# A change to a kernel

A Trainium2 kernel in raw Bass. Each change is traced through the code before it is run; then its result is given, and at the end why.

## The inputs

From the reference program:

~~~python
kernel_name = 'mk_xattn_ffn_d1_seqx_r4_c5d6ed'
~~~

The reference program's inputs, by name, type and shape:

~~~text
x: float32 [4, 512, 256]
ctx_1024: float32 [4, 512, 256]
L0_xattn_wq: float32 [256, 256]
L0_xattn_bq: float32 [256]
L0_xattn_wk: float32 [256, 256]
L0_xattn_bk: float32 [256]
L0_xattn_wv: float32 [256, 256]
L0_xattn_bv: float32 [256]
L0_xattn_wo: float32 [256, 256]
L0_xattn_bo: float32 [256]
L0_ffn_positions: int32 [256]
L0_ffn_theta: float32 [32]
L0_ffn_gamma1: float32 [256]
L0_ffn_gamma2: float32 [256]
L0_ffn_q_w: float32 [256, 1024]
L0_ffn_q_b: float32 [1024]
L0_ffn_k_w: float32 [256, 1024]
L0_ffn_k_b: float32 [1024]
L0_ffn_v_w: float32 [256, 1024]
L0_ffn_v_b: float32 [1024]
L0_ffn_o_w: float32 [1024, 256]
L0_ffn_o_b: float32 [256]
L0_ffn_router_w: float32 [256, 31]
L0_ffn_router_b: float32 [31]
L0_ffn_sh_w1: float32 [256, 256]
L0_ffn_sh_b1: float32 [256]
L0_ffn_sh_w2: float32 [256, 256]
L0_ffn_sh_b2: float32 [256]
L0_ffn_re_w1: float32 [31, 256, 256]
L0_ffn_re_b1: float32 [31, 256]
L0_ffn_re_w2: float32 [31, 256, 256]
L0_ffn_re_b2: float32 [31, 256]
~~~

## The kernel

This version passes the check below. Parts that the changes do not touch are left out, as marked.

~~~python
from contextlib import ExitStack
import numpy as np
import concourse.bass as bass
from concourse import mybir
from concourse.alu_op_type import AluOpType as ALU
F32 = mybir.dt.float32
F32R = mybir.dt.float32r
BF16 = mybir.dt.bfloat16
I32 = mybir.dt.int32
U32 = mybir.dt.uint32
ACT = mybir.ActivationFunctionType
AX = mybir.AxisListType
P = 128
B, S, D = 4, 512, 256
TOK = B * S
TILES = TOK // P
SB = S // P
DC = D // P
H = 16
D1 = D // H
D2 = 64
W2 = H * D2
QUADS = B * H // 4
E = 31
TOPK = 3
FF = 256
# ... lines 27 to 37 left out
KCOL = [0, 512, 1024, 896]
KLEN = [S - P * kb for kb in range(SB)]
PCOLS = sum(KLEN)
# ... lines 41 to 48 left out
    def sb(self, name, shape, dt=F32):
        return self.stack.enter_context(self.nc.sbuf_tensor(f"{self.tag}_{name}", shape, dt))
    def ps(self, name, cols=512):
        return self.stack.enter_context(self.nc.psum_tensor(f"{self.tag}_{name}", [P, cols], F32))
    def sem(self, name):
        self.sems.append(self.nc.alloc_semaphore(f"{self.tag}_{name}"))
        return self.sems[-1]
def interleaved(x):
    return x.rearrange("t d n -> d t n")
def make_identities(nc, c):
    a = Alloc(nc, "const")
    c.ident = c.sb("ident", [P, P])
    c.ident_r = c.sb("ident_r", [P, P], F32R)
    c.mask_qk = c.sb("mask_qk", [P, S])
    with a.stack:
        filled, shaped, turned = a.sem("filled"), a.sem("shaped"), a.sem("turned")
        block = a.stack.enter_context(nc.Block())
        @block.gpsimd
        def _(pool):
            pool.memset(c.ident[:, :], 0.0).then_inc(filled, 1)
            pool.memset(c.mask_qk[:, :], 0.0).then_inc(filled, 1)
# ... lines 70 to 75 left out
        def _(dve):
            dve.wait_ge(shaped, 1)
            dve.tensor_scalar(c.ident_r[:, :], c.ident[:, :], -1.0, None, ALU.mult).then_inc(turned, 1)
            dve.wait_ge(turned, 1)
            dve.wait_ge(shaped, 2)
def project1(nc, c, t):
    a = Alloc(nc, "p1")
    with a.stack:
# ... lines 84 to 94 left out
        qb = [a.ps(f"qb{i}") for i in range(2)]
# ... lines 96 to 105 left out
        counted, turned, theta_in, reduced, sine = (a.sem(n) for n in ("counted", "turned", "theta_in", "reduced", "sine"))
        theta, angle, whole, turn = a.sb("theta", [P, 1]), a.sb("angle", [P, S]), a.sb("whole", [P, S]), a.sb("turn", [P, 2, S])
# ... lines 108 to 121 left out
        def _(sp):
# ... lines 123 to 131 left out
            for u in range(4 * B):
# ... lines 133 to 135 left out
                for n, src in enumerate((high, low, high) if is_q else (high, high, low)):
                    sp.dma_start(dst[n], src[:, u % 4, :].bitcast(F32)).then_inc(stack_out[u % 4], 16)
# ... lines 138 to 146 left out
        def _(act):
# ... lines 148 to 151 left out
            act.dma_start(bv[:, :], t["L0_xattn_bv"].to_broadcast([P, D])).then_inc(w_in, 16)
            act.wait_ge(w_in, 16 * 6)
            act.activation(bq4[:, :], bq[:, :], ACT.Copy, scale=SCALE).then_inc(bq_scaled, 1)
            def turned_ctx(b):
                for k in range(DC):
                    n = DC * b + k
                    act.wait_ge(c_turned, n + 1)
                    act.activation(cT[:, k, S * b:S * b + S], tb[n % 2][:, :], ACT.Copy).then_inc(c_copied, 1)
            def unit(u):
# ... lines 161 to 166 left out
                act.activation(full[:, u % 4, :], qb[u % 2][:, :], ACT.Identity,
                               bias=(bq4 if is_q else bk)[:, m:m + 1], scale=SCALE if is_q else 1.0).then_inc(qk_full, 1)
# ... lines 169 to 181 left out
            for n, table in enumerate((c.sin, c.cos)):
                act.wait_ge(reduced, n + 1)
                act.activation(table[:, :], turn[:, n, :], ACT.Sin).then_inc(sine, 1)
# ... lines 185 to 188 left out
        def _(pe):
            def turn(src, banks, b, copied, turned):
                for k in range(DC):
                    n = DC * b + k
                    if n >= 2:
                        pe.wait_ge(copied, n - 1)
                    for s in range(SB):
                        mm = pe.transpose(banks[n % 2][:, P * s:P * s + P], src[:, SB * b + s, P * k:P * k + P],
                                          c.ident[:, :])
                    mm.then_inc(turned, 1)
# ... lines 199 to 234 left out
        def _(dve):
            def angles():
                dve.wait_ge(counted, 1)
                dve.tensor_copy(angle[:, :], count[:, :]).then_inc(turned, 1)
                dve.wait_ge(theta_in, 64)
                dve.wait_ge(turned, 1)
                dve.tensor_scalar(angle[:, :], angle[:, :], theta[:, 0:1], None, ALU.mult).then_inc(turned, 1)
                dve.wait_ge(turned, 2)
                n = 2
                for i, quarter in enumerate((0.0, 0.25)):
# ... lines 245 to 255 left out
                    for s in steps:
                        s().then_inc(turned, 1)
                        n += 1
                        dve.wait_ge(turned, n)
                    dve.tensor_scalar(tr, tr, -PI_BELOW, None, ALU.max).then_inc(reduced, 1)
            def norm(b):
# ... lines 262 to 270 left out
                dve.reciprocal(rstd[:, 2, tiles], rstd[:, 1, tiles]).then_inc(norm_step, 1)
                dve.wait_ge(norm_step, 2 * b + 2)
                for i in range(SB * b, SB * b + SB):
                    dve.tensor_scalar(xl[:, i, :], x[:, i, :], mv[:, i, 0:1], rstd[:, 2, i:i + 1],
                                      ALU.subtract, ALU.mult).then_inc(xl_ready, 1)
# ... lines 276 to 305 left out
def attention1(nc, c, t):
    a = Alloc(nc, "a1")
    HEADS = B * H
# ... lines 309 to 312 left out
    with a.stack:
        qm, km, zero = c.qm1, c.km1, c.zero
        vals = a.sb("vals", [P, 2, SB, 4, 32])
        probs = a.sb("probs", [P, 8, PCOLS])
# ... lines 317 to 319 left out
        sc = [a.ps(f"sc{i}") for i in range(3)]
# ... lines 321 to 326 left out
        scored, reduced, turned, row_set, st_done, exp_done, masked = (a.sem(n) for n in (
            "scored", "reduced", "turned", "row_set", "st_done", "exp_done", "masked"))
        pv_done, o_copied, first_in, inverted = (a.sem(n) for n in ("pv_done", "o_copied", "first_in", "inverted"))
        block = a.stack.enter_context(nc.Block())
        def ge(eng, sem, it, per_pass, const):
            if not isinstance(it, int):
                assert PEELED * per_pass + const > 0
                eng.wait_ge(sem, per_pass * it + const)
            elif per_pass * it + const > 0:
                eng.wait_ge(sem, per_pass * it + const)
# ... lines 337 to 347 left out
        def _(sp):
            def load_stacks(it, j):
                for r in range(4 * j, 4 * j + 4):
                    ge(sp, st_done, it, 24, 3 * (r - 8) + 3)
                    head = slice(D1 * r, D1 * r + D1)
                    sp.dma_start(qm[0:SP1, r, :].bitcast(F32), interleaved(t["qs1"][it][:, head, :])).then_inc(loaded[r], 16)
                    sp.dma_start(km[0:SP1, r, :].bitcast(F32), interleaved(t["ks1"][it][:, head, :])).then_inc(loaded[r], 16)
                    sp.dma_start(qm[KR:KR + 1, r, :].bitcast(F32), zero[:, :]).then_inc(loaded[r], 16)
            def load_values(it, j):
                ge(sp, pv_done, it, 8, 4 * j - 4)
                src = t["vs1"][2 * it + j].rearrange("(kb p) d -> p kb d", p=P)
                sp.dma_start(vals[:, j % 2, :, :, :].rearrange("p kb h d -> p kb (h d)"), src).then_inc(v_loaded[j % 2], 16)
# ... lines 360 to 362 left out
            def next_stage():
                for sl in range(2):
                    sp.wait_ge(stored[sl], 16 * SB // 2)
                for m in range(DC):
                    heads = t["o1"][2 * m:2 * m + 2].rearrange("q h d n -> (q h) d n")
                    sp.dma_start(c.rT[:, 0, m, :], heads[:, D1:D1 + 1, :].to_broadcast([8, D1, S])).then_inc(first_in, 16)
                    sp.dma_start(c.oT[:, 0, m, :], heads[:, 0:D1, :]).then_inc(first_in, 16)
                sp.dma_start(c.wo[:, :, :], t["L0_xattn_wo"].rearrange("(k p) n -> p k n", p=P)).then_inc(c.small_in, 16)
                sp.dma_start(c.bo[:, :], t["L0_xattn_bo"].to_broadcast([P, D])).then_inc(c.small_in, 16)
                sp.dma_start(c.g1[:, :], t["L0_ffn_gamma1"].to_broadcast([P, D])).then_inc(c.small_in, 16)
# ... lines 373 to 403 left out
        def _(pool):
            def select(cols):
                pool.nop(nofuse=True)
                return pool.affine_select(out=cols, in_=cols, compare_op=ALU.is_ge, fill=0.0, base=0,
                                          pattern=[[0, cols.shape[1]], [1, P]], channel_multiplier=-1)
            def step(it, r):
                if there(it, r - 2):
                    h = r - 2
                    for n, (lo, hi) in enumerate(((0, P), (S, S + P), (KCOL[3], KCOL[2] + P))):
                        ge(pool, exp_done, it, 24, 3 * h + n + 1)
                        select(probs[:, h % 8, lo:hi].rearrange("p (b n) -> p b n", n=P)).then_inc(masked, 1)
            steps(pool, step, HEADS + 1)
            for m in range(DC):
                pool.wait_ge(inverted, m + 1)
                pool.tensor_tensor(c.oT[:, 0, m, :], c.oT[:, 0, m, :], c.rT[:, 0, m, :], ALU.mult).then_inc(c.o_scaled, 1)
        @block.tensor
        def _(pe):
            def score(out, sl, qb, n):
                return pe.matmul(out, qm[:, sl, P * qb:P * qb + P], km[:, sl, 0:n], start=True, stop=True)
            def shifted(sl, kb):
                return pe.matmul(st[:, KCOL[kb]:KCOL[kb] + KLEN[kb]], km[:, sl, P * kb:P * kb + P], qm[:, sl, P * kb:S],
                                 start=True, stop=True)
            def values(n, kb):
                for hq in range(4):
                    mm = pe.matmul(ob[32 * hq:32 * hq + 32, P * kb:S], vals[:, n % 2, kb, hq, :],
                                   probs[:, (4 * n + hq) % 8, KCOL[kb]:KCOL[kb] + KLEN[kb]],
                                   start=(kb == 0), stop=(kb == 3), tile_position=(0, 32 * hq))
                return mm
            def step(it, r):
                new, old, mid, late = there(it, r), there(it, r - 2), there(it, r - 1), there(it, r - 6)
                h, sl, osl = r - 2, r % 8, (r - 2) % 8
                if new:
                    pe.wait_ge(loaded[r], 16 * NLOAD * (it + 1))
                    ge(pe, reduced, it, 24, 3 * r - 2)
                    score(sc[0][:, :], sl, 3, S).then_inc(scored, 1)
                    ge(pe, reduced, it, 24, 3 * r - 1)
                    score(sc[2][:, 0:2 * P], sl, 1, 2 * P).then_inc(scored, 1)
                if old:
                    ge(pe, row_set, it, 8, r - 1)
                    ge(pe, exp_done, it, 24, 3 * (h - 1) + 1)
                    shifted(osl, 0).then_inc(st_done, 1)
                    ge(pe, exp_done, it, 24, 3 * (h - 1) + 2)
                    shifted(osl, 1)
                if late:
# ... lines 448 to 451 left out
                    if j == 0:
                        ge(pe, o_copied, it, 2, n)
                if old:
                    shifted(osl, 3).then_inc(st_done, 1)
                if late:
                    values(n, j).then_inc(pv_done, 1)
                if mid:
                    ge(pe, reduced, it, 24, 3 * (r - 1) + 3)
                    ge(pe, row_set, it, 8, r - 1)
                    for qb in range(SB):
                        mm = pe.matmul(mrow[0:1, P * qb:P * qb + P], mxr[:, (r - 1) % 2, qb:qb + 1], c.ident_r[:, :],
                                       start=True, stop=True)
                    mm.then_inc(turned, 1)
                if new:
                    ge(pe, reduced, it, 24, 3 * r)
                    score(sc[1][:, 0:3 * P], sl, 2, 3 * P)
                    score(sc[1][:, 3 * P:S], sl, 0, P).then_inc(scored, 1)
                if old:
                    ge(pe, exp_done, it, 24, 3 * h)
                    shifted(osl, 2).then_inc(st_done, 1)
            pe.wait_ge(c.rows1, 4)
            steps(pe, step, HEADS + 5)
        @block.scalar
        def _(act):
            def step(it, r):
                def exps(u):
                    h = r - 2
                    ge(act, st_done, it, 24, 3 * h + u + 1)
                    lo, hi = S * u, min(S * u + S, PCOLS)
                    act.activation(probs[:, h % 8, lo:hi], st[:, lo:hi], ACT.Exp).then_inc(exp_done, 1)
                if there(it, r - 2):
                    ge(act, pv_done, it, 8, 4 * ((r - 10) // 4) + 4)
                    exps(0)
                    exps(1)
                if there(it, r - 1):
                    h = r - 1
                    ge(act, turned, it, 8, h + 1)
                    act.activation(qm[KR:KR + 1, h % 8, :], mrow[0:1, :], ACT.Copy).then_inc(row_set, 1)
# ... lines 490 to 495 left out
                if p % 4 == 3 and there(it, p):
                    n = p // 4
                    ge(act, pv_done, it, 8, p + 1)
                    ge(act, stored[n % 2], it, 16, 16 * (n // 2))
                    act.activation(osb[:, n % 2, :], ob[:, :], ACT.Copy).then_inc(o_copied, 1)
            steps(act, step, HEADS + 5)
        @block.vector
        def _(dve):
            def largest(it, r, src, qb):
                n = P * qb + P
                dve.nop(nofuse=True)
                return dve.tensor_tensor_reduce(
                    out=junk[:, JUNK[qb]:JUNK[qb] + n], in0=src, in1=c.mask_qk[:, S - n:S], scale=1.0, scalar=-3e38,
                    op0=ALU.add, op1=ALU.max, accum_out=mxr[:, r % 2, qb:qb + 1])
            def step(it, r):
                if there(it, r):
                    ge(dve, turned, it, 8, r - 1)
                    ge(dve, scored, it, 24, 3 * r + 1)
                    largest(it, r, sc[0][:, :], 3).then_inc(reduced, 1)
                    ge(dve, scored, it, 24, 3 * r + 2)
                    largest(it, r, sc[2][:, 0:2 * P], 1).then_inc(reduced, 1)
                    ge(dve, scored, it, 24, 3 * r + 3)
                    largest(it, r, sc[1][:, 0:3 * P], 2)
                    largest(it, r, sc[1][:, 3 * P:S], 0).then_inc(reduced, 1)
            steps(dve, step, HEADS - 1)
            dve.wait_ge(first_in, 32 * DC)
            for m in range(DC):
                dve.reciprocal(c.rT[:, 0, m, :], c.rT[:, 0, m, :]).then_inc(inverted, 1)
def attention2(nc, c, t):
# ... lines 525 to 547 stand in the diff
        def ge(eng, sem, n):
            if n > 0:
                eng.wait_ge(sem, n)
        def rows(qb):
            return slice(JUNK[qb], JUNK[qb] + P * qb + P)
        @block.sync
        def _(sp):
            def load_head(h):
                ge(sp, scored, 3 * (h - SLOTS) + 3)
                cols = slice(32 * (h % 4), 32 * (h % 4) + 32)
                quad_q, quad_k = t["qs2"][h // 4], t["ks2"][h // 4]
                sl = h % SLOTS
                for dst, src in ((ka[0:D2, sl, :], quad_k[0]), (km[0:D2, sl, :], quad_k[1]),
                                 (qa[0:D2, sl, :], quad_q[0]), (qa[D2:P, sl, :], quad_q[1])):
                    sp.dma_start(dst.bitcast(F32), interleaved(src[:, cols, :])).then_inc(loaded[sl], 16)
            def load_values(n):
                ge(sp, pv_done, 2 * (n - VR) + 2)
                sp.dma_start(vals[:, n % VR, :, :, :].rearrange("p kb h d -> p kb (h d)"),
                             t["vs2"][n].rearrange("(kb p) d -> p kb d", p=P)).then_inc(v_loaded[n % VR], 16)
            def inputs_stored(batches):
                for i in range(4):
# ... lines 569 to 576 stand in the diff
                load_head(2 * p)
# ... lines 578 to 604 stand in the diff
                sl, n = h % SLOTS, P * qb + P
                pe.matmul(out[:, 0:n], qa[:, sl, P * qb:n], ka[:, sl, 0:n], start=True, stop=False)
# ... lines 607 to 613 stand in the diff
                for kb in kbs:
# ... lines 615 to 621 stand in the diff
            for r in range(HEADS + TURN + 2):
                u, p, half = r - TURN, (r - TURN - 2) // 2, r % 2
                if head(r):
                    pe.wait_ge(loaded[r % SLOTS], 64 * (r // SLOTS + 1))
                    pe.wait_ge(doubled, r + 1)
# ... lines 627 to 633 stand in the diff
                    ge(pe, reduced, 3 * (r - 1) + 2)
# ... lines 635 to 642 stand in the diff
                    score(sc[1][:, 3 * P:S], r, 0).then_inc(scored, 1)
                if 0 <= p < PAIRS:
# ... lines 645 to 658 stand in the diff
                u, h, p = r - TURN - 1, r - 1, (r - TURN - 4) // 2
# ... lines 660 to 672 stand in the diff
        @block.vector
        def _(dve):
# ... lines 675 to 696 stand in the diff
                    dve.wait_ge(scored, 3 * r + 2)
                    largest(r, sc[2], 1).then_inc(reduced, 1)
                if head(u):
                    turned_copy(u, 1)
                if head(r):
# ... lines 702 to 709 stand in the diff
    def add(self, instruction, by=1):
        self.n += by
        instruction.then_inc(self.sem, by)
        return self.n
def inverse_root(dve, r, cols, tick, rooted, n):
    v, root, inv, out = (r[:, i, cols] for i in range(4))
    dve.wait_ge(rooted, n)
    k = tick.add(dve.reciprocal(inv, root))
    dve.wait_ge(tick.sem, k)
    k = tick.add(dve.tensor_mul(out, inv, inv))
    dve.wait_ge(tick.sem, k)
    k = tick.add(dve.tensor_mul(out, out, v))
    dve.wait_ge(tick.sem, k)
    k = tick.add(dve.tensor_scalar(out, out, -0.5, 1.5, ALU.mult, ALU.add))
    dve.wait_ge(tick.sem, k)
    k = tick.add(dve.tensor_mul(out, out, inv))
    dve.wait_ge(tick.sem, k)
def project2(nc, c, t):
    a = Alloc(nc, "p2")
    with a.stack:
        oT, rT, x, wo, bo, g1, bqk, bv = c.oT, c.rT, c.x, c.wo, c.bo, c.g1, c.bqk, c.bv
        srec = a.sb("srec", [(B - 1) * H, S])
# ... lines 732 to 734 left out
        r1, r2 = a.sb("r1", [P, 4, TILES]), a.sb("r2", [P, 4, TILES])
# ... lines 736 to 773 left out
        def _(sp):
            sp.dma_start(srec[:, :], t["o1"][SB:, :, D1, :].rearrange("q h n -> (q h) n")).then_inc(s_in, 16)
            def load(b):
# ... lines 777 to 780 left out
                for m in range(DC):
# ... lines 782 to 788 left out
                    sp.dma_start(rT[:, b % 2, m, :], heads.to_broadcast([8, D1, S])).then_inc(o_in[b], 16)
            def store(b):
                sp.wait_ge(xn_done, SB * (b + 1))
                for src, name in ((x1, "x1"), (xn, "xn")):
                    sp.dma_start(t[name][SB * b:SB * b + SB].rearrange("s p d -> p s d"), src[:, b % 2, :, :])\
# ... lines 794 to 823 left out
        def _(act):
            def high_weight(i):
                act.activation(wh[i][:, :, :], c.wqkv[:, i, :, :], ACT.Copy).then_inc(split_h, 1)
            def aside(b, n):
                cols = slice(SB * b, SB * b + SB)
                if n == 3:
                    act.wait_ge(root_asked, 2 * b + 1)
                    act.activation(r1[:, 1, cols], r1[:, 0, cols], ACT.Sqrt).then_inc(rooted, 1)
                if n == 4:
# ... lines 833 to 835 left out
                    for i in range(SB):
                        m = SB * b + i
                        act.activation(xn[:, b % 2, i, :], x1[:, b % 2, i, :], ACT.Identity, bias=shift[:, m:m + 1],
                                       scale=r1[:, 3, m:m + 1]).then_inc(xf_done, 1)
                    for i in range(SB):
# ... lines 841 to 844 left out
                        act.activation(sq[:, :], xn[:, b % 2, i, :], ACT.Square, accum_out=ssum[:, m:m + 1]).then_inc(squared, 1)
                if n == 5:
                    act.wait_ge(root_asked, 2 * b + 2)
                    act.activation(r2[:, 1, cols], r2[:, 0, cols], ACT.Sqrt).then_inc(rooted, 1)
            def parts(b):
                for k in range(DC):
                    act.wait_ge(t_done, DC * b + k + 1)
                    act.activation(xh[:, k, b % 2, :], op[k][:, :], ACT.Copy).then_inc(h_copied, 1)
            def value_half(n):
# ... lines 854 to 857 left out
                act.activation(vout[:, i % 2, S * half:S * half + S], vb[half][:, :], ACT.Copy).then_inc(v_full, 1)
            def rotated_high(u):
                if u >= ROT:
                    act.wait_ge(u_out[u % ROT], 64 * (u // ROT))
                for half in range(2):
                    act.wait_ge(rotated, 2 * u + half + 1)
                    act.activation(roth[:, u % ROT, half, :], rot[:, u % ROT, half, :], ACT.Copy).then_inc(rot_high, 1)
# ... lines 865 to 881 left out
        def _(pe):
# ... lines 883 to 894 left out
            def turn(b):
                pe.wait_ge(xn_done, SB * (b + 1))
                for k in range(DC):
                    for i in range(SB):
                        mm = pe.transpose(op[k][:, P * i:P * i + P], xn[:, b % 2, i, P * k:P * k + P], c.ident[:, :])
                    mm.then_inc(t_done, 1)
            def unit(u):
# ... lines 902 to 906 left out
                for half in range(2):
                    cols = slice(2 * P * g + P * half, 2 * P * g + P * half + P)
# ... lines 909 to 915 left out
            def value_half(n):
                i, half = n // 2, n % 2
                b, cols = i // SB, slice(S * half, S * half + S)
# ... lines 919 to 942 left out
        def _(pool):
            def aside(b, n):
                if n == 0:
                    pool.wait_ge(o_in[b], 16 * 2 * DC)
                    for m in range(DC):
                        pool.tensor_tensor(oT[:, b % 2, m, :], oT[:, b % 2, m, :], rT[:, b % 2, m, :], ALU.mult).then_inc(c.o_scaled, 1)
# ... lines 949 to 981 left out
        def _(dve):
            tick = Tally(tick_s)
            def aside(b, n):
                cols = slice(SB * b, SB * b + SB)
# ... lines 986 to 1000 left out
                if n == 3:
                    dve.tensor_scalar(r1[:, 0, cols], mv[:, cols, 1], EPS, None, ALU.add).then_inc(root_asked, 1)
                if n == 4:
                    dve.wait_ge(root_asked, 2 * b + 1)
                    inverse_root(dve, r1, cols, tick, rooted, 2 * b + 1)
                    dve.scalar_tensor_tensor(out=shift[:, cols], in0=mv[:, cols, 0], scalar=-1.0, in1=r1[:, 3, cols],
                                             op0=ALU.mult, op1=ALU.mult).then_inc(shifted, 1)
                if n == 5:
                    dve.wait_ge(squared, SB * (b + 1))
                    dve.tensor_scalar(r2[:, 0, cols], ssum[:, cols], 1.0 / D, EPS, ALU.mult, ALU.add).then_inc(root_asked, 1)
                if n == 6:
                    dve.wait_ge(root_asked, 2 * b + 2)
                    inverse_root(dve, r2, cols, tick, rooted, 2 * b + 2)
                    for i in range(SB):
                        m = SB * b + i
                        dve.scalar_tensor_tensor(out=xn[:, b % 2, i, :], in0=xn[:, b % 2, i, :], scalar=r2[:, 3, m:m + 1],
                                                 in1=g1[:, :], op0=ALU.mult, op1=ALU.mult).then_inc(xn_done, 1)
# ... lines 1018 to 1021 left out
            def unit(u):
# ... lines 1023 to 1025 left out
                for n, (half, table) in enumerate(((0, cos), (1, sin), (0, sin), (1, cos))):
                    if u >= 2:
                        dve.wait_ge(rotated, 2 * (u - 2) + n // 2 + 1)
                    dve.scalar_tensor_tensor(out=prod[:, u % 2, n, :], in0=ub[2 * (u % 2) + half][:, :],
                                             scalar=bqk[:, is_k, 2 * g + half:2 * g + half + 1], in1=table[:, :],
                                             op0=ALU.add, op1=ALU.mult).then_inc(prods, 1)
# ... lines 1032 to 1039 left out
            dve.reciprocal(srec[:, :], srec[:, :]).then_inc(srec_done, 1)
# ... lines 1041 to 1055 left out
def mix(nc, c, t):
    a = Alloc(nc, "mx")
    with a.stack:
        CH = W2 // P
        oT, ow = c.o2, c.ow
        ob, g2, sb2 = (a.sb(n, [P, D]) for n in ("ob", "g2", "sb2"))
        rb, sb1 = a.sb("rb", [P, E]), a.sb("sb1", [P, FF // P])
# ... lines 1063 to 1065 left out
        ssum, r2 = a.sb("ssum", [P, TILES]), a.sb("r2", [P, 4, TILES])
        anT = a.sb("anT", [P, DC, S])
        hid = a.sb("hid", [P, FF // P, S])
        op, tp, hp, yp = ([a.ps(f"{n}{i}") for i in range(2)] for n in ("op", "tp", "hp", "yp"))
# ... lines 1070 to 1079 left out
        TURN = CH - 3
# ... lines 1081 to 1106 left out
        def _(act):
# ... lines 1108 to 1110 left out
            for dst, name in ((ob, "L0_ffn_o_b"), (g2, "L0_ffn_gamma2"), (sb2, "L0_ffn_sh_b2"), (rb, "L0_ffn_router_b")):
                act.dma_start(dst[:, :], t[name].to_broadcast([P, dst.shape[1]])).then_inc(small_in, 16)
# ... lines 1113 to 1116 left out
            def pre(b):
                for i in range(SB):
# ... lines 1119 to 1123 left out
                    act.activation(an[:, b % 2, i, :], ao[:, b % 2, i, :], ACT.Square, accum_out=ssum[:, n:n + 1]).then_inc(squared, 1)
                act.wait_ge(root_asked, b + 1)
                cols = slice(SB * b, SB * b + SB)
                act.activation(r2[:, 1, cols], r2[:, 0, cols], ACT.Sqrt).then_inc(rooted, 1)
            def post(b):
                for k in range(DC):
# ... lines 1130 to 1132 left out
                    act.activation(anT[:, k, :], tp[k][:, :], ACT.Copy).then_inc(t_copied, 1)
# ... lines 1134 to 1145 left out
        def _(pe):
            def turn(b):
                pe.wait_ge(an_done, SB * (b + 1))
                if b:
                    pe.wait_ge(l_done, b)
                else:
                    pe.wait_ge(small_in, 16 * NSMALL)
                for k in range(DC):
                    for i in range(SB):
                        mm = pe.transpose(tp[k][:, P * i:P * i + P], an[:, b % 2, i, P * k:P * k + P], c.ident[:, :])
                    mm.then_inc(t_done, 1)
# ... lines 1157 to 1213 left out
        def _(dve):
# ... lines 1215 to 1222 left out
            def norm(b):
                cols = slice(SB * b, SB * b + SB)
                dve.wait_ge(squared, SB * (b + 1))
                dve.tensor_scalar(r2[:, 0, cols], ssum[:, cols], 1.0 / D, EPS, ALU.mult, ALU.add).then_inc(root_asked, 1)
                dve.wait_ge(root_asked, b + 1)
                inverse_root(dve, r2, cols, tick, rooted, b + 1)
                for i in range(SB):
                    n = SB * b + i
                    dve.scalar_tensor_tensor(out=an[:, b % 2, i, :], in0=ao[:, b % 2, i, :], scalar=r2[:, 3, n:n + 1],
                                             in1=g2[:, :], op0=ALU.mult, op1=ALU.mult).then_inc(an_done, 1)
# ... lines 1233 to 1241 left out
            def logits(b):
                dve.wait_ge(l_mul, b + 1)
                dve.tensor_tensor(c.logits[:, SB * b:SB * b + SB, :],
                                  tp[0][:, 0:32 * SB].rearrange("p (i e) -> p i e", e=32)[:, :, 0:E],
                                  rb[:, :].rearrange("p (o e) -> p o e", o=1).to_broadcast([P, SB, E]), ALU.add).then_inc(l_done, 1)
# ... lines 1247 to 1261 left out
def route(nc, c, t):
    a = Alloc(nc, "rt")
    with a.stack:
        IX = NT + 2
        lg, ex, pos = (a.sb(n, [P, TILES, E]) for n in ("lg", "ex", "pos"))
        mx, tot, inv = (a.sb(n, [P, TILES]) for n in ("mx", "tot", "inv"))
# ... lines 1268 to 1335 left out
        def _(pe):
# ... lines 1337 to 1346 left out
            pe.matmul(row_b[0:1, 0:P], of_tile[:, :], c.ident[:, :], start=True, stop=True).then_inc(rowed, 1)
# ... lines 1348 to 1353 left out
        def _(dve):
# ... lines 1355 to 1358 left out
            dve.tensor_tensor(lg[:, :, :], c.logits[:, :, :], over_experts(mx[:, :]), ALU.subtract).then_inc(l_ready, 1)
            dve.wait_ge(set_up, 10)
            for dst, src in ((e_nof, e_no), (j_nof, j_no), (t_nof, t_no), (row_nof, row_no), (p_nof, p_no)):
                dve.tensor_copy(dst[:, :], src[:, :]).then_inc(numbers, 1)
# ... lines 1363 to 1418 left out
def experts(nc, c, t):
    a = Alloc(nc, "ex")
    with a.stack:
# ... lines 1422 to 1432 left out
        id_set, turned, x_copied, w_copied, h_mul, h_done, y_mul, y_copied = (a.sem(n) for n in (
            "id_set", "turned", "x_copied", "w_copied", "h_mul", "h_done", "y_mul", "y_copied"))
        block = a.stack.enter_context(nc.Block())
        def ge(eng, sem, it, per_pass, const):
            if not isinstance(it, int):
                assert PEELED * per_pass + const > 0
                eng.wait_ge(sem, per_pass * it + const)
            elif per_pass * it + const > 0:
                eng.wait_ge(sem, per_pass * it + const)
# ... lines 1442 to 1472 left out
        def _(pe):
            def step(it, r):
                if there(it, r):
# ... lines 1476 to 1480 left out
                    mm.then_inc(turned, 1)
# ... lines 1482 to 1503 left out
        def _(act):
            def step(it, r):
# ... lines 1506 to 1513 left out
                if there(it, r - 2):
# ... lines 1515 to 1517 left out
                    act.activation(y[:, n % 4, :], yb[n % 2][:, 0:D], ACT.Copy).then_inc(y_copied, 1)
            steps(act, step, NT + 1)
        @block.vector
        def _(dve):
            def step(it, r):
# ... lines 1523 to 1525 left out
                ge(dve, turned, it, 4, r + 1)
# ... lines 1527 to 1529 left out
def combine(nc, c, t, out):
    a = Alloc(nc, "cb")
    with a.stack:
# ... lines 1533 to 1553 left out
        def _(pe):
            pe.wait_ge(gate_ready, 1)
            for b in range(B):
                if b >= 2:
                    pe.wait_ge(g_copied, b - 1)
                for i in range(SB):
                    mm = pe.transpose(gt_b[b % 2][0:E, P * i:P * i + P], gate[:, SB * b + i, :], c.ident[:, :])
# ... lines 1561 to 1568 left out
        def _(act):
            for b in range(B):
                act.wait_ge(g_turned, b + 1)
                act.activation(gateT[:, S * b:S * b + S], gt_b[b % 2][0:E, :], ACT.Copy).then_inc(g_copied, 1)
        @block.vector
        def _(dve):
            tick = Tally(tick_s)
            for k in range(TOPK):
                gates = c.gates[:, :, k:k + 1].to_broadcast([P, TILES, E])
                n = tick.add(dve.tensor_tensor(picked[:, k, :, :], c.oh[:, k, :, :], gates, ALU.mult))
# ... lines 1579 to 1581 left out
            for i in range(TILES):
# ... lines 1583 to 1585 left out
                for k in range(TOPK):
                    dve.wait_ge(summed, ADDS * i + k + 1)
                    dve.scalar_tensor_tensor(out=c.base[:, i, :], in0=y[:, i % RING, k, :], scalar=c.gates[:, i, k:k + 1],
                                             in1=c.base[:, i, :], op0=ALU.mult, op1=ALU.add).then_inc(summed, 1)
        @block.sync
        def _(sp):
            sp.dma_start(b2[:, :], t["L0_ffn_re_b2"]).then_inc(b2_in, 16)
            for i in range(TILES):
                sp.wait_ge(summed, ADDS * (i + 1))
                sp.dma_start(out[i // SB, P * (i % SB):P * (i % SB) + P, :], c.base[:, i, :]).then_inc(out_s, 16)
            sp.wait_ge(out_s, 16 * TILES)
NAMES = ["x", "ctx_1024", "L0_xattn_wq", "L0_xattn_bq", "L0_xattn_wk", "L0_xattn_bk", "L0_xattn_wv",
         "L0_xattn_bv", "L0_xattn_wo", "L0_xattn_bo", "L0_ffn_theta", "L0_ffn_gamma1", "L0_ffn_gamma2",
         "L0_ffn_q_w", "L0_ffn_q_b", "L0_ffn_k_w", "L0_ffn_k_b", "L0_ffn_v_w", "L0_ffn_v_b", "L0_ffn_o_w",
         "L0_ffn_o_b", "L0_ffn_router_w", "L0_ffn_router_b", "L0_ffn_sh_w1", "L0_ffn_sh_b1", "L0_ffn_sh_w2",
         "L0_ffn_sh_b2", "L0_ffn_re_w1", "L0_ffn_re_b1", "L0_ffn_re_w2", "L0_ffn_re_b2"]
def program(nc, t, out):
    def scratch(name, shape, dt=F32):
        t[name] = nc.dram_tensor(name, shape, dt).ap()
    scratch("qs1", (B * H // 8, 3, P, S))
    scratch("ks1", (B * H // 8, 3, P, S))
    scratch("vs1", (QUADS, S, 4 * 2 * D1))
    scratch("o1", (QUADS, 4, 32, S))
# ... lines 1609 to 1614 stand in the diff
    scratch("x1", (TILES, P, D))
    scratch("xn", (TILES, P, D))
    c = Alloc(nc, "keep")
    c.keep = c
    with c.stack:
        c.w1_loads = DC * B + 1
        c.w1_in, c.w2_in, c.wqkv_in = c.sem("w1_in"), c.sem("w2_in"), c.sem("wqkv_in")
        c.small_in, c.o_scaled, c.ow_in = (c.sem(n) for n in ("small_in", "o_scaled", "ow_in"))
        c.stack_out = [c.sem(f"stack_out{i}") for i in range(4)]
        c.v1_out = [c.sem(f"v1_out{i}") for i in range(4)]
        c.u_out = [c.sem(f"u_out{i}") for i in range(4)]
        c.v2_out, c.resid_out = ([c.sem(f"{n}{i}") for i in range(2)] for n in ("v2_out", "resid_out"))
        make_identities(nc, c)
        rope = Alloc(nc, "rope")
        with rope.stack:
            c.cos, c.sin, c.cos_q, c.sin_q = (rope.sb(n, [P, S]) for n in ("cos", "sin", "cos_q", "sin_q"))
            c.oT = rope.sb("oT", [P, 2, DC, S])
            c.rot, c.roth = rope.sb("rot", [P, 4, 2, S]), rope.sb("roth", [P, 4, 2, S], F32R)
            c.vout = rope.sb("vout", [P, 4 * W2])
            c.qm1, c.km1 = rope.sb("qm1", [P, 8, S], F32R), rope.sb("km1", [P, 8, S], F32R)
# ... lines 1635 to 1644 left out
        o2_w2 = c.sb("o2_w2", [P, B * H // 2 * S])
        c.o2 = o2_w2[:, :].rearrange("p (g n) -> p g n", n=S)
# ... lines 1647 to 1660 left out
def kernel(**inputs):
# ... lines 1662 to 1666 left out
    for n in ("L0_ffn_q_w", "L0_ffn_k_w", "L0_ffn_q_b", "L0_ffn_k_b"):
        w = x[n].reshape(-1, 4, 4, D2 // 2, 2)
# ... lines 1669 to 1684 left out
~~~

## The check

Each version is built for the chip and then run in the instruction-level simulator with its race detector on. The run must end, and the outputs must be finite and agree with the reference within bounds. A version can fail by a data race, a semaphore race, a deadlock, NaN or inf, wrong values, a read of memory that it has not written, or a refusal by the build. The simulator fills memory that was never written with NaN and refuses most reads of bytes that still belong to an earlier tile. The race detector takes semaphore waits and drains, with what follows from them, as order. Queue order serves between TensorE's matmuls and transposes, except in the row-tile case below; on another engine it does not order a compute instruction's write after an earlier compute instruction's read, whatever the distance. It also counts as data races, when nothing orders them, two engines on one PSUM bank and 32-partition quadrant, reads included; two matmuls from different row tiles of one tiling mode into one bank and quadrant; and two Pool instructions in which different Q7 cores both read or both write the same 16 partitions, the cores being counted from each operand's start partition. A wait on an engine's compute instruction covers its earlier compute instructions. Most reads of SBUF or PSUM bytes last written under another tensor's name are refused, padding included.

## Change 1, to the kernel above

~~~diff
--- before.py
+++ after.py
@@ -525,23 +525,27 @@
     a = Alloc(nc, "a2")
     HEADS = B * H
     PAIRS = HEADS // 2
-    SLOTS, SM, PR, PT, VR = 8, 2, 4, 4, 3
+    SLOTS, SM, PR, PT, VR, RR = 8, 2, 4, 4, 3, 6
     TURN = 4
+    GROUPS = HEADS // 8
+    TCOL = [0, 512, 1024, 1280]
+    TCOLS = TCOL[3] + KLEN[3]
     with a.stack:
         qa, ka, km = (a.sb(n, [P, SLOTS, S], F32R) for n in ("qa", "ka", "km"))
         vals = a.sb("vals", [P, VR, SB, 4, D2])
-        sm, probs, pt = a.sb("sm", [P, SM, PCOLS]), a.sb("probs", [P, PR, PCOLS]), a.sb("pt", [P, PT, PCOLS])
-        mx, neg = a.sb("mx", [P, 2, SB]), a.sb("neg", [P, 2, SB])
-        sums, inv = a.sb("sums", [P, PR, SB]), a.sb("inv", [P, PR, SB])
+        sm, probs, pt = a.sb("sm", [P, SM, PCOLS]), a.sb("probs", [P, PR, PCOLS]), a.sb("pt", [P, PT, TCOLS])
+        neg, sums, inv = a.sb("neg", [P, 2, SB]), a.sb("sums", [P, 2, 8 * SB]), a.sb("inv", [8 * SB, 2, P])
+        rb = a.sb("rb", [P, RR, S])
         sc = [a.ps(f"sc{i}") for i in range(3)]
         tp = a.ps("tp", 1536)
         ob = [a.ps(f"ob{i}") for i in range(2)]
         loaded = [a.sem(f"loaded{i}") for i in range(SLOTS)]
         v_loaded = [a.sem(f"v_loaded{i}") for i in range(VR)]
-        zeroed, doubled, scored, reduced, negated, exp_done = (a.sem(n) for n in (
-            "zeroed", "doubled", "scored", "reduced", "negated", "exp_done"))
-        inverted, normed, turned, t_dve, t_act, pv_done, o_copied = (a.sem(n) for n in (
-            "inverted", "normed", "turned", "t_dve", "t_act", "pv_done", "o_copied"))
+        r_in = [a.sem(f"r_in{i}") for i in range(RR)]
+        zeroed, doubled, scored, reduced, exp_done, s_turned = (a.sem(n) for n in (
+            "zeroed", "doubled", "scored", "reduced", "exp_done", "s_turned"))
+        inverted, inv_out, turned, t_dve, t_act, pv_done, o_copied, scaled = (a.sem(n) for n in (
+            "inverted", "inv_out", "turned", "t_dve", "t_act", "pv_done", "o_copied", "scaled"))
         block = a.stack.enter_context(nc.Block())
         def head(h):
             return 0 <= h < HEADS
@@ -569,8 +573,19 @@
                     sp.wait_ge(c.u_out[i], 64 * 2 * batches)
                 for i in range(2):
                     sp.wait_ge(c.v2_out[i], 16 * 2 * batches)
+            def spread_sums(g):
+                sp.wait_ge(inverted, g + 1)
+                sp.dma_start(t["r2"][g], inv[:, g % 2, :]).then_inc(inv_out, 16)
+                sp.wait_ge(inv_out, 16 * (g + 1))
+                for p in range(4 * g, 4 * g + 4):
+                    ge(sp, scaled, p - RR + 1)
+                    for hh in range(2):
+                        src = t["r2"][g, SB * (2 * (p % 4) + hh):SB * (2 * (p % 4) + hh) + SB, :].rearrange("(o s) n -> o (s n)", o=1)
+                        sp.dma_start(rb[D2 * hh:D2 * hh + D2, p % RR, :], src.to_broadcast([D2, S])).then_inc(r_in[p % RR], 16)
             inputs_stored(1)
             for p in range(PAIRS):
+                if p % 4 == 1 and p >= 13:
+                    spread_sums((p - 13) // 4)
                 if p == H // 2:
                     inputs_stored(B)
                     sp.dma_start(c.ow[:, :, :], t["L0_ffn_o_w"].rearrange("(k p) n -> p k n", p=P)).then_inc(c.ow_in, 16)
@@ -578,27 +593,26 @@
                 load_head(2 * p + 1)
                 if p % 2:
                     load_values(p // 2)
+            for g in range(GROUPS - 3, GROUPS):
+                spread_sums(g)
         @block.gpsimd
         def _(pool):
             def double(h):
                 sl = h % SLOTS
                 pool.wait_ge(loaded[sl], 64 * (h // SLOTS + 1))
                 ge(pool, doubled, h)
-                ge(pool, normed, 4 * (h - 5) + 4)
+                ge(pool, scaled, (h - 14) // 2 + 1)
                 pool.tensor_copy(ka[D2:P, sl, :], ka[0:D2, sl, :].bitcast(F32)).then_inc(doubled, 1)
-            def normalise(h):
-                pool.wait_ge(doubled, min(h + 5, HEADS))
-                pool.wait_ge(inverted, h + 1)
-                for qb in (3, 1, 2, 0):
-                    part = probs[:, h % PR, rows(qb)]
-                    pool.tensor_scalar(part, part, inv[:, h % PR, qb:qb + 1], None, ALU.mult).then_inc(normed, 1)
-            double(0)
-            double(1)
-            for r in range(HEADS + 2):
-                if head(r + 2):
-                    double(r + 2)
-                if head(r - 2):
-                    normalise(r - 2)
+            def scale(p):
+                pool.wait_ge(doubled, min(2 * p + 15, HEADS))
+                pool.wait_ge(r_in[p % RR], 32 * (p // RR + 1))
+                pool.wait_ge(o_copied, p + 1)
+                pool.tensor_tensor(c.o2[:, p, :], c.o2[:, p, :], rb[:, p % RR, :], ALU.mult).then_inc(scaled, 1)
+            for h in range(HEADS + 14):
+                if head(h):
+                    double(h)
+                if h % 2 == 0 and h >= 14:
+                    scale((h - 14) // 2)
         @block.tensor
         def _(pe):
             def score(out, h, qb):
@@ -607,7 +621,7 @@
                 return pe.matmul(out[:, 0:n], qa[:, sl, P * qb:n], km[:, sl, 0:n], start=False, stop=True)
             def turn(h, kb):
                 for qb in range(kb, SB):
-                    col = KCOL[kb] + P * (qb - kb)
+                    col = TCOL[kb] + P * (qb - kb)
                     mm = pe.transpose(tp[:, col:col + P], probs[:, h % PR, JUNK[qb] + P * kb:JUNK[qb] + P * kb + P], c.ident[:, :])
                 return mm
             def values(p, kbs):
@@ -615,7 +629,7 @@
                     for hh in range(2):
                         h = 2 * p + hh
                         mm = pe.matmul(ob[p % 2][D2 * hh:D2 * hh + D2, P * kb:S], vals[:, p // 2 % VR, kb, h % 4, :],
-                                       pt[:, h % PT, KCOL[kb]:KCOL[kb] + KLEN[kb]],
+                                       pt[:, h % PT, TCOL[kb]:TCOL[kb] + KLEN[kb]],
                                        start=(kb == 0), stop=(kb == 2), tile_position=(0, D2 * hh))
                 return mm
             pe.wait_ge(zeroed, 1)
@@ -627,7 +641,7 @@
                     ge(pe, reduced, 3 * (r - 1) + 1)
                     score(sc[0], r, 3).then_inc(scored, 1)
                 if head(u):
-                    pe.wait_ge(normed, 4 * u + 4)
+                    pe.wait_ge(exp_done, 4 * u + 4)
                     ge(pe, t_dve, 2 * (u - 1) + 1)
                     turn(u, 0).then_inc(turned, 1)
                 if head(r):
@@ -635,8 +649,7 @@
                     score(sc[2], r, 1).then_inc(scored, 1)
                 if head(u):
                     ge(pe, t_dve, 2 * (u - 1) + 2)
-                    turn(u, 1)
-                    turn(u, 3).then_inc(turned, 1)
+                    turn(u, 1).then_inc(turned, 1)
                 if head(r):
                     ge(pe, reduced, 3 * (r - 1) + 3)
                     score(sc[1], r, 2)
@@ -645,14 +658,19 @@
                     if half == 0:
                         pe.wait_ge(v_loaded[p // 2 % VR], 16 * (p // 2 // VR + 1))
                         pe.wait_ge(t_dve, 2 * (2 * p + 1) + 2)
+                        pe.wait_ge(t_act, 2 * p + 2)
                         ge(pe, o_copied, p - 1)
                         values(p, (0, 3))
                     else:
-                        pe.wait_ge(t_act, 2 * p + 2)
                         values(p, (1, 2)).then_inc(pv_done, 1)
                 if head(u):
                     ge(pe, t_act, u)
-                    turn(u, 2).then_inc(turned, 1)
+                    turn(u, 2)
+                    turn(u, 3).then_inc(turned, 1)
+                if u % 8 == 7 and head(u):
+                    g = u // 8
+                    ge(pe, inverted, g)
+                    pe.transpose(sc[2][0:8 * SB, 3 * P:S], sums[:, g % 2, :], c.ident[:, :]).then_inc(s_turned, 1)
         @block.scalar
         def _(act):
             for r in range(HEADS + TURN + 3):
@@ -660,13 +678,16 @@
                 if head(u):
                     act.wait_ge(turned, 3 * u + 3)
                     ge(act, pv_done, (u - PT) // 2 + 1)
-                    act.activation(pt[:, u % PT, KCOL[2]:PCOLS], tp[:, KCOL[2]:PCOLS], ACT.Copy).then_inc(t_act, 1)
+                    act.activation(pt[:, u % PT, TCOL[2]:TCOLS], tp[:, TCOL[2]:TCOLS], ACT.Copy).then_inc(t_act, 1)
                 if head(h):
-                    act.wait_ge(negated, h + 1)
+                    act.wait_ge(reduced, 3 * h + 3)
                     ge(act, turned, 3 * (h - PR) + 3)
+                    if h % 8 == 0:
+                        ge(act, s_turned, h // 8 - 1)
                     for qb in (3, 1, 2, 0):
                         act.activation(probs[:, h % PR, rows(qb)], sm[:, h % SM, rows(qb)], ACT.Exp, bias=neg[:, h % 2, qb:qb + 1],
-                                       accum_out=sums[:, h % PR, qb:qb + 1]).then_inc(exp_done, 1)
+                                       scale=-1.0, accum_out=sums[:, h // 8 % 2, SB * (h % 8) + qb:SB * (h % 8) + qb + 1])\
+                           .then_inc(exp_done, 1)
                 if r % 2 == 0 and 0 <= p < PAIRS:
                     act.wait_ge(pv_done, p + 1)
                     act.activation(c.o2[:, p, :], ob[p % 2][:, :], ACT.Copy).then_inc(o_copied, 1)
@@ -675,22 +696,20 @@
             def largest(h, src, qb):
                 n = P * qb + P
                 dve.nop(nofuse=True)
-                return dve.tensor_tensor_reduce(out=sm[:, h % SM, rows(qb)], in0=src[:, 0:n], in1=c.mask_qk[:, S - n:S], scale=1.0,
-                                                scalar=-3e38, op0=ALU.add, op1=ALU.max, accum_out=mx[:, h % 2, qb:qb + 1])
+                return dve.tensor_tensor_reduce(out=sm[:, h % SM, rows(qb)], in0=src[:, 0:n], in1=c.mask_qk[:, S - n:S], scale=-1.0,
+                                                scalar=3e38, op0=ALU.add, op1=ALU.min, accum_out=neg[:, h % 2, qb:qb + 1])
             def turned_copy(u, n):
                 dve.wait_ge(turned, 3 * u + n + 1)
                 ge(dve, pv_done, (u - PT) // 2 + 1)
-                dve.tensor_copy(pt[:, u % PT, S * n:S * n + S], tp[:, S * n:S * n + S]).then_inc(t_dve, 1)
+                cols = slice(TCOL[n], TCOL[n] + KLEN[n])
+                dve.tensor_copy(pt[:, u % PT, cols], tp[:, cols]).then_inc(t_dve, 1)
             dve.memset(km[D2:P, :, :].bitcast(F32), 0.0).then_inc(zeroed, 1)
             for r in range(HEADS + TURN):
-                u, h = r - TURN, r - 2
+                u = r - TURN
                 if head(r):
                     dve.wait_ge(scored, 3 * r + 1)
                     ge(dve, exp_done, 4 * (r - SM) + 4)
                     largest(r, sc[0], 3).then_inc(reduced, 1)
-                if head(h):
-                    dve.wait_ge(exp_done, 4 * h + 4)
-                    dve.reciprocal(inv[:, h % PR, :], sums[:, h % PR, :]).then_inc(inverted, 1)
                 if head(u):
                     turned_copy(u, 0)
                 if head(r):
@@ -702,8 +721,11 @@
                     dve.wait_ge(scored, 3 * r + 3)
                     largest(r, sc[1], 2)
                     largest(r, sc[1][:, 3 * P:S], 0).then_inc(reduced, 1)
-                    dve.wait_ge(reduced, 3 * r + 3)
-                    dve.tensor_scalar(neg[:, r % 2, :], mx[:, r % 2, :], -1.0, None, ALU.mult).then_inc(negated, 1)
+                if u % 8 == 7 and head(u):
+                    g = u // 8
+                    dve.wait_ge(s_turned, g + 1)
+                    ge(dve, inv_out, 16 * (g - 1))
+                    dve.reciprocal(inv[:, g % 2, :], sc[2][0:8 * SB, 3 * P:S]).then_inc(inverted, 1)
 class Tally:
     def __init__(self, sem):
         self.sem, self.n = sem, 0
@@ -1609,6 +1631,7 @@
     scratch("qs2", (QUADS, 2, 2, P, S))
     scratch("ks2", (QUADS, 2, 2, P, S))
     scratch("vs2", (QUADS, S, 4 * D2))
+    scratch("r2", (B * H // 8, 8 * SB, P))
     scratch("an", (TOK, D))
     scratch("ye", (P * NT, D))
     scratch("r1", (QUADS, 4, S))
~~~

### Trace

1. Hunks in order.
   - Constants: adds `RR=6`, `GROUPS=8` (HEADS 64), `TCOL=[0,512,1024,1280]` and `TCOLS=1280+128=1408`.
   - Buffers: `pt` is widened, `mx` dropped, and `sums` becomes `[P,2,32]`. `inv` becomes `[32,2,128]`, and `rb[P,6,512]` is new.
   - Semaphores: `negated` and `normed` go. `r_in[6]`, `s_turned`, `inv_out` and `scaled` come.
   - sync: `spread_sums(g)` stores `inv` to DRAM `r2` and broadcasts it into `rb`.
   - gpsimd: `normalise` is removed and `scale(p)` multiplies `c.o2`. `double` gets a new wait on `scaled`.
   - tensor: `turn` and `values` use `TCOL`, turn 3 moves beside turn 2, and every eighth head `sums` is transposed into `sc[2][0:32,384:512]`.
   - scalar: the exp uses `scale=-1.0`, waits on `reduced`, and accumulates into the grouped `sums`.
   - vector: min of the negated scores goes into `neg`. The per-head reciprocal is replaced by one per group, read from `sc[2]`.
   - program: adds DRAM scratch `r2` of (8, 32, 128).

2. Shapes of the new layout. KLEN is 512, 384, 256, 128. kb 0 fills tp columns 0..511 (bank 0), kb 1 fills 512..895 (bank 1), kb 2 fills 1024..1279 and kb 3 fills 1280..1407 (both bank 2). No matmul crosses a bank. ACT copies `1024:1408`, which turns 2 and 3 write. DVE copies 0..511 and 512..895. The gap 896..1023 is never read: `cols = slice(TCOL[n], TCOL[n] + KLEN[n])`.

3. Algebra. With scale -1, op0 add and op1 min, is the mask still right? If the reduction instruction computes (in0 op0 in1) times scale, `sm` is the negated masked score and `neg` its minimum, which is minus the maximum. Then exp(-1·sm + neg) = exp(score - max), matching the earlier form. The initial 3e38 suits a min. The ACT affine is scale·in + bias, as the Trainium skill's page "ScalarE: Activation LUTs" states. This closes apart from where the scale applies, which the printed lines do not define.

4. `neg` has two slots. Writer `largest(r)` waits for `exp_done` 4(r-2)+4 before its first write, so head r-2's readers are finished. ACT waits `reduced` 3h+3, after all four reductions. Closed.

5. `sums` slots. ACT at h=16 reuses slot 0 and waits `s_turned` 1, the transpose of g=0. PE at u=7 has waited `exp_done` 4·7+4=32, so all 32 columns are written before the transpose. Closed by `pe.wait_ge(exp_done, 4 * u + 4)`.

6. Where does the sums transpose land? It lands in bank sc[2], quadrant 0, because its output is partitions 0..31. The score accumulation pairs in that bank are both issued earlier on PE, so no group is open and clearing bits harms nothing. The question is the bank's DVE readers. Take g=0: u=7, r=11.
   - PE at r=11 waits in order: `loaded`, `doubled` 12, `reduced` 31, `exp_done` 32, `t_dve` 13, `reduced` 32, `t_dve` 14, `reduced` 33. Half is 1, so no value waits come in that trip. Then `t_act` 7, and `ge(pe, inverted, 0)` emits nothing.
   - DVE at r=11 waits `scored` 35 and runs `largest(r, sc[2], 1)`, which reports `reduced` 35.

   PE's highest requirement on `reduced` before the transpose is 33, the end of head 10. `t_dve` 14 is copy 1 of u=6, issued in DVE trip 10. `t_act` 7 is ACT's copy of u=6, which follows PE's turns in trip 10. `exp_done` 32 is head 7. None of these follows the DVE read of sc[2] in trip 11. So the PE write and the DVE read touch one bank and quadrant unordered. The disjoint columns (384..511 against 0..255) do not help, since the Trainium skill's page "PSUM — Partial Sum Buffer" says to guard by bank and quadrant, not by address.

7. The other side of the same bank: DVE's reciprocal reads `sc[2][0:32,384:512]` after `reduced` 36. PE trip 12 then issues `score(sc[2], 12, 1)`. Its waits are `loaded`, `doubled` 13, `reduced` 34, `exp_done` 36 (head 8), `t_dve` 15 (copy 0 of u=7, before the reciprocal) and `reduced` 35. `inverted` is next awaited only in trip 19. So this score may write the bank while the reciprocal reads it. This is a second unordered pair, and both belong to trips 11 and 12.

8. Pool, first trips. `double(h)` waits `scaled` ≥ (h-14)//2+1. h=12 gives 0 and h=13 gives -1+1=0, so neither emits a wait. h=14 gives 1. The increments come from `scale`, and the first call is at h=14, after `double(14)` in the same trip:
   `if head(h): double(h)` then `if h % 2 == 0 and h >= 14: scale((h - 14) // 2)`.
   So `double(14)` awaits an increment that only a later instruction on its own queue makes. `scale(0)` also wants `doubled` 15, which `double(14)` would supply. Pool stops for ever, and PE stops at r=14 waiting `doubled` 15.

9. Does that stall prevent steps 6 and 7? PE trip 11 needs `doubled` 12, and trip 12 needs 13. `double(0)` to `double(13)` run without any `scaled` wait. Loads of heads up to 13 need only `scored` for head 5, and SP reaches `spread_sums(0)` at p=13, after heads 0..25 are requested. Load 22 needs head 14 scored, so SP stalls later, but heads to 21 are in. PE, ACT and DVE therefore execute trips 11 and 12 in full before the stall.

10. SP spreading, if it were reached. `spread_sums(0)` waits `inverted` 1, stores, waits `inv_out` 16, and then reads `r2` back, so the DRAM readback is ordered. Row 4·(2(p%4)+hh)+qb matches column 4(h%8)+qb, and flattening 4×128 gives 512 query columns. DVE rewrites `inv` slot g%2 after `inv_out` 16(g-1), which covers store g-2. `rb` reuse waits `scaled` p-5. These close.

11. Pool `scale`. All operands are SBUF, fp32 and on the same partitions, so it is legal without PSUM. It follows `o_copied` p+1. `probs` reuse waits `turned` 3(h-4)+3, now issued with turn 3. The `values` call for kbs (0,3) now waits `t_act` first, which covers kb 3. Closed.

12. Space grows by 12 KiB for `rb`, 2 KiB for `pt` and about 1 KiB for `inv`. The total rests on omitted allocations and cannot be formed.

13. Weighing. Two faults are certain on every schedule: the unordered sc[2] bank accesses at r=11 and 12, and the Pool self-wait at h=14. The bank accesses all execute before PE can stop at r=14, so the race should be reported first. The hang is the close alternative if stalls are reported ahead of races. The forecast is a PSUM bank race between the sums transpose or next score on TensorE and the Vector reads of sc[2].

Verdict before the run: it fails with a data race (chance of passing: 2 in 100).

### Result

The version failed with a data race.

~~~text
PsumBankConflict: PSUM bank conflict (core 0): DVE READ(a2_sc2) and the earlier PE WRITE(a2_sc2) both use PSUM bank 2, partitions 0-31, and nothing orders them: the earlier instruction is PE instruction #2025 and engine DVE is only synchronized with PE instructions through #2010.
Prior Instruction I-6187 :  PE Matmult out=[dt.float32@a2_sc2_set+384:[[512, 32], [1, 128]]] in=[dt.float32@keep_ident_set:[[128, 128], [1, 128]], dt.float32@a2_sums_set:[[64, 128], [1, 32]]] start_tensor_calc=True stop_tensor_calc=True is_transpose=True tile_size=(128, 32) tile_position=(0, 0)  update:S[a2_s_turned]++1
Current Instruction I-8826 : DVE TENSOR_TENSOR_REDUCE_ADD_MIN out=[dt.float32@a2_sm_set+1408:[[2560, 128], [1, 256]], dt.float32@a2_neg_set+5:[[8, 128], [1, 1]]] in=[dt.float32@a2_sc2_set:[[512, 128], [1, 256]], dt.float32@keep_mask_qk_set+256:[[512, 128], [1, 256]], 300000000000000000000000000000000000000, -1] isa_opcode=174 verify=True op_name=TENSOR_TENSOR_REDUCE_ADD_MIN rd1_en=True subdim=0 shape=CustomDveShape.TTSS imm2=0.0 row=2 perf_max=0 stateful=False 
~~~

## Trying a fix

Step 6 found it: PE #2025 is the `sums` transpose of trip 11; DVE, synchronized only through #2010, reads 256 columns for head 11 (`a2_neg_set+5`). Missing are `reduced` 3r+2 before it and step 7's `inverted` before the next score. Step 8's Pool self-wait needs mending too.

~~~diff
--- before.py
+++ after.py
@@ -585,6 +585,6 @@
             inputs_stored(1)
             for p in range(PAIRS):
-                if p % 4 == 1 and p >= 13:
-                    spread_sums((p - 13) // 4)
+                if p % 4 == 1 and p >= 9:
+                    spread_sums((p - 9) // 4)
                 if p == H // 2:
                     inputs_stored(B)
@@ -594,5 +594,5 @@
                 if p % 2:
                     load_values(p // 2)
-            for g in range(GROUPS - 3, GROUPS):
+            for g in range(GROUPS - 2, GROUPS):
                 spread_sums(g)
         @block.gpsimd
@@ -602,5 +602,5 @@
                 pool.wait_ge(loaded[sl], 64 * (h // SLOTS + 1))
                 ge(pool, doubled, h)
-                ge(pool, scaled, (h - 14) // 2 + 1)
+                ge(pool, scaled, (h - 15) // 2 + 1)
                 pool.tensor_copy(ka[D2:P, sl, :], ka[0:D2, sl, :].bitcast(F32)).then_inc(doubled, 1)
             def scale(p):
@@ -647,4 +647,5 @@
                 if head(r):
                     ge(pe, reduced, 3 * (r - 1) + 2)
+                    ge(pe, inverted, u // 8)
                     score(sc[2], r, 1).then_inc(scored, 1)
                 if head(u):
@@ -671,4 +672,5 @@
                     g = u // 8
                     ge(pe, inverted, g)
+                    pe.wait_ge(reduced, 3 * min(r, HEADS - 1) + 2)
                     pe.transpose(sc[2][0:8 * SB, 3 * P:S], sums[:, g % 2, :], c.ident[:, :]).then_inc(s_turned, 1)
         @block.scalar
~~~

Both `sc[2]` handovers become waits on work already issued. Pool's count now names only earlier scales. A hidden cycle also goes: `scale(0)` stops Pool at `doubled` 15, while `spread_sums(0)` at p=13 follows loads needing head 17 scored; at p=9 they need head 9. Groups 0 to 5 spread in the loop, 6 and 7 after it. The remaining risk is where the reduction applies its scale of -1. Chance of passing: 80 in 100.

The patched version passed the check.

The pass bears out both added waits on PE and the Pool and SP edits as a set; no hunk ran alone, and the patched version was not run on a chip. That the spread at p=13 would have hung rests on the printed lines only. The patch cures the fault and keeps the change's layout. It gives up the overlap of the reciprocal with PE's next score into `sc[2]`, and SP holds later loads back four pairs earlier. The kept `ge(pe, inverted, g)` is now redundant.

## Why change 1 failed

The check states the rule: two engines on one PSUM bank and 32-partition quadrant need an order, whatever the columns. Before the change PE wrote `sc[2]` only with scores: `reduced` ordered each after the previous Vector read, and `scored` ordered the next read after it. The parked transpose and the reciprocal were a write and a read outside that exchange.

A chip could be harmed: the Trainium skill's PSUM page measures TensorE writes overlapping VectorE reads in one bank and quadrant as `PSUM_COLLISION` with wrong read data, disjoint columns included. Whether these two overlap in time was not run.

The trace in hindsight. The forecast before the first run was right. Step 6 decided it, with 33 awaited against 35 reported.

Step 7's second pair holds too. The failing run's message does not show it; the patched version orders it with `ge(pe, inverted, u // 8)`.

Step 8's self-wait also holds, though the failing run did not report it. The patched count (h - 15)//2 + 1 is 0 at h=14 and 1 at h=15, after `scale(0)`.

Mending that count alone would leave a cycle, which the try's forecast names. `load_head(25)`, the last before `spread_sums(0)` at p=13, waits for `scored` 54, that is head 17. Pool, stopped in `scale(0)`, has doubled only heads 0 to 14. The failing run did not reach this.

Step 3 left the place of the scale in the reduction open. The patch leaves those lines alone and the outputs agreed within bounds, so the change's form computes what the kernel needs. Step 12's total rested on left-out allocations; both versions were built.

To carry over. When a write is added in spare columns of a PSUM bank and quadrant that another engine reads, find what orders it against the reads on either side of it, by a wait or by what follows from one. Here that means comparing the semaphore values awaited before the write with the value that the nearby read reports. Do the same for the new read and the next write.
